# A change to a kernel

A Trainium2 kernel in raw Bass. Each change is traced through the code before it is run; then its result is given, and at the end why.

## The inputs

The reference program's inputs, by name, type and shape:

~~~text
x: float32 [12500, 256]
src: int32 [212500]
dst: int32 [212500]
L0_gnn_W_gcn: float32 [256, 64]
L0_gnn_b_gcn: float32 [64]
L0_gnn_g0: float32 [64]
L0_gnn_beta0: float32 [64]
L0_gnn_W1: float32 [64, 256]
L0_gnn_a_src1: float32 [4, 64]
L0_gnn_a_dst1: float32 [4, 64]
L0_gnn_b1: float32 [256]
L0_gnn_g1: float32 [256]
L0_gnn_beta1: float32 [256]
L0_gnn_W2: float32 [256, 256]
L0_gnn_a_src2: float32 [4, 64]
L0_gnn_a_dst2: float32 [4, 64]
L0_gnn_b2: float32 [256]
L0_gnn_g2: float32 [256]
L0_gnn_beta2: float32 [256]
L0_ffn_gamma: float32 [256]
L0_ffn_beta: float32 [256]
L0_ffn_Wr: float32 [256, 8]
L0_ffn_br: float32 [8]
L0_ffn_W1: float32 [8, 256, 512]
L0_ffn_b1: float32 [8, 512]
L0_ffn_W2: float32 [8, 512, 256]
L0_ffn_b2: float32 [8, 256]
~~~

## The kernel

This version passes the check below. Parts that the changes do not touch are left out, as marked.

~~~python
from contextlib import ExitStack
import concourse.bass as bass
from concourse import mybir
P = 128
F32 = mybir.dt.float32
BF16 = mybir.dt.bfloat16
I32 = mybir.dt.int32
U32 = mybir.dt.uint32
ALU = mybir.AluOpType
ACT = mybir.ActivationFunctionType
AX = mybir.AxisListType.X
MAX = bass.bass_isa.ReduceOp.max
HEADS, HID = 4, 64
FEAT = HEADS * HID
ROW = FEAT + HEADS
WIDE = FEAT + 2 * HEADS
CH = 4
GE = CH * P
RING = 4
# ... lines 20 to 48 left out
class Mem:
# ... lines 50 to 52 left out
    def sb(self, name, shape, dt=F32):
        return self.ctx.enter_context(self.nc.sbuf_tensor(self.stage + name, shape, dt))
    def ps(self, name, shape=(P, 512), dt=F32):
        return self.ctx.enter_context(self.nc.psum_tensor(self.stage + name, list(shape), dt))
# ... lines 57 to 65 left out
class Shapes:
    def __init__(self, n, e, experts, hidden):
# ... lines 68 to 71 left out
        self.NG = -(-e // GE)
        self.LAST = e - (self.NG - 1) * GE
# ... lines 74 to 83 left out
def wait(eng, sem, count):
    if not isinstance(count, int) or count > 0:
        eng.wait_ge(sem, count)
# ... lines 87 to 99 left out
def build_constants(nc, M, K, S):
# ... lines 101 to 103 left out
    count_i = M.sb("count_i", [P, P], I32)
    count = M.sb("count", [P, P])
    part_i = M.sb("part_i", [P, 1], I32)
# ... lines 107 to 109 left out
    K.update(ident=ident, ones=ones, zeros=zeros, count=count, part=part, eps=eps, real=real)
    filled, counted = M.sem("const_filled"), M.sem("const_counted")
    with nc.Block() as block:
# ... lines 113 to 121 left out
        def _(dve):
# ... lines 123 to 126 left out
            dve.tensor_copy(count[:, :], count_i[:, :])
# ... lines 128 to 130 left out
def build_edge_tables(nc, M, K, S, src, dst, mod_rows):
    N, E, NG, NT, GT, LAST = S.N, S.E, S.NG, S.NT, S.GT, S.LAST
    src_t = M.sb("src_t", [P, NG, CH], I32)
    mod_t = M.sb("mod_t", [P, NG, CH])
    win_t = M.sb("win_t", [P, NG, CH])
    first_w = M.sb("first_w", [P, NG], I32)
    in_first = M.sb("in_first", [P, NG])
    in_next = M.sb("in_next", [P, NG])
    spread_ok = M.sb("spread_ok", [1, 1], I32)
    lw = M.sb("lead_w", [GT, NT])
    K.update(src_t=src_t, mod_t=mod_t, win_t=win_t, first_w=first_w, in_first=in_first, in_next=in_next,
# ... lines 142 to 146 left out
    with ExitStack() as scope:
        T = Mem(nc, scope)
        raw_d = T.sb("raw_d", [GT, NT, GE], I32)
        raw_s = T.sb("raw_s", [GT, NT, GE], I32)
        win_i = T.sb("win_i", [GT, NT, GE], I32)
        mod_i = T.sb("mod_i", [GT, NT, GE], I32)
        flat = K["feat"][0:GT, :, :].rearrange("p w f -> p (w f)")
        f_dst, f_src, f_win = [flat[:, n * NT * GE:(n + 1) * NT * GE].rearrange("p (t e) -> p t e", t=NT)
                               for n in range(3)]
        f_mod = T.sb("f_mod", [GT, NT, GE])
        b_mod = T.sb("b_mod", [GT, NT, GE], BF16)
        least = T.sb("least", [GT, NT])
        most = T.sb("most", [GT, NT])
        least_i = T.sb("least_i", [GT, NT], I32)
        lw_i = T.sb("lw_i", [GT, NT], I32)
        lm_i = T.sb("lm_i", [GT, NT], I32)
# ... lines 163 to 168 left out
        nowhere = T.sb("nowhere", [1, GE])
        turn = [T.ps(f"turn{i}") for i in range(2)]
        def rows(x, t, full):
            return x[t * GT * GE:(t * GT + full) * GE].rearrange("(g e) -> g e", e=GE)
        @nc_block(nc)
        def _(block):
            @block.sync
            def _(sp):
                for raw, x, got in ((raw_d, dst, loaded_d), (raw_s, src, loaded_s)):
                    if raw is raw_s:
                        sp.wait_ge(filled, 1)
                    for t in range(NT):
                        full = GT if t < NT - 1 else GT - 1
                        if full:
                            sp.dma_start(raw[0:full, t, :], rows(x, t, full)).then_inc(got, 16)
                    tail = x[(NG - 1) * GE:E].rearrange("(a e) -> a e", a=1)
                    sp.dma_start(raw[GT - 1:GT, NT - 1, 0:LAST], tail).then_inc(got, 16)
                if LAST < GE:
                    before = dst[(NG - 1) * GE - (GE - LAST):(NG - 1) * GE].rearrange("(a e) -> a e", a=1)
                    sp.dma_start(raw_d[GT - 1:GT, NT - 1, LAST:GE], before).then_inc(loaded_d, 16)
# ... lines 189 to 191 left out
                if LAST < GE:
                    sp.dma_start(f_mod[GT - 1:GT, NT - 1, LAST:GE], nowhere[0:1, LAST:GE]).then_inc(padded, 16)
# ... lines 194 to 200 left out
            def _(dve):
                link = Chain(dve, step)
                dve.memset(nowhere[:, :], NOWHERE)
                dve.wait_ge(loaded_d, 16 * (NT - (GT == 1) + 1 + (LAST < GE)))
# ... lines 205 to 219 left out
                dve.tensor_copy(lwb[:, :, :], lw[:, :].unsqueeze(2).to_broadcast([GT, NT, P]))
                dve.tensor_copy(lmb[:, :, :], lm[:, :].unsqueeze(2).to_broadcast([GT, NT, P]))
# ... lines 222 to 228 left out
                for t in range(NT):
                    g = slice(t * GT, (t + 1) * GT)
                    for f, out in ((f_src, src_t), (f_win, win_t), (f_mod, mod_t)):
                        dve.wait_ge(turned, n + 1)
                        v = turn[n % 2][:, 0:CH * GT].rearrange("p (c g) -> p g c", c=CH)
# ... lines 234 to 242 left out
            def _(pe):
                n = 0
                pe.wait_ge(rows_ready, 3)
                if LAST < GE:
                    pe.wait_ge(padded, 16)
                for t in range(NT):
                    for f in (f_src, f_win, f_mod):
                        if n >= 2:
                            pe.wait_ge(taken, n - 1)
                        for c in range(CH):
# ... lines 253 to 271 left out
def build_any_degrees(nc, M, K, S):
# ... lines 273 to 275 left out
    Q = 4 * CH
    with ExitStack() as scope:
        T = Mem(nc, scope)
        cb = T.sb("deg_count", [P, P], BF16)
        mb = T.sb("deg_mod", [P, NG * CH], BF16)
        wb = T.sb("deg_win", [P, NG * CH], BF16)
# ... lines 282 to 284 left out
        acc = T.ps("deg_ps")
        @nc_block(nc)
        def _(block):
            @block.vector
            def _(dve):
                def program(dve):
                    link = Chain(dve, step)
                    dve.memset(zb[:, :], 0.0).then_inc(built, 1)
                    dve.tensor_copy(cb[:, :], K["count"][:, :])
                    dve.tensor_copy(mb[:, :], K["mod_t"][:, :, :].rearrange("p g c -> p (g c)"))
                    link(dve.tensor_copy(wb[:, :], K["win_t"][:, :, :].rearrange("p g c -> p (g c)")))
                    def hots(i, b):
# ... lines 297 to 299 left out
                        dve.tensor_tensor(hot_m[:, b, :, :], cb[:, :].unsqueeze(1).to_broadcast([P, Q, P]),
                                          mb[:, at].unsqueeze(2).to_broadcast([P, Q, P]), ALU.is_equal)
                        dve.tensor_tensor(hot_w[:, b, :, :], cb[:, 0:NW].unsqueeze(1).to_broadcast([P, Q, NW]),
                                          wb[:, at].unsqueeze(2).to_broadcast([P, Q, NW]),
# ... lines 304 to 327 left out
def build_gcn_input(nc, M, K, S, x, W_gcn, mod_rows):
    N, NW, NWP, TAIL, WB, NB, NG = S.N, S.NW, S.NWP, S.TAIL, S.WB, S.NB, S.NG
    EIGHT = 8
# ... lines 331 to 340 left out
    with ExitStack() as scope:
        T = Mem(nc, scope)
        wg = T.sb("w_gcn", [P, 2, HID])
# ... lines 344 to 349 left out
        mods = T.sb("gi_mods", [P, RING, EIGHT, GE], BF16)
        equal = T.sb("gi_equal", [P, MINE, GE], BF16)
        away = T.sb("gi_away", [P, EIGHT - MINE, GE], BF16)
        same = T.sb("gi_same", [P, EIGHT - MINE, GE], BF16)
        less_p = T.sb("gi_less_p", [P, 1])
        ps_t = [T.ps(f"gi_pt{i}") for i in range(2)]
        ps_o = [T.ps(f"gi_po{i}") for i in range(2)]
        @nc_block(nc)
        def _(block):
            @block.sync
            def _(sp):
# ... lines 361 to 367 left out
                def spread(i, c):
# ... lines 369 to 371 left out
                    rows = mod_rows[bass.ds(o * EIGHT, EIGHT), :].rearrange("(a g) e -> a (g e)", a=1)
                    sp.dma_start(mods[:, c, :, :].rearrange("p g e -> p (g e)"),
                                 rows.to_broadcast([P, EIGHT * GE])).then_inc(mods_in[c], 16)
                pace(sp, NO, [(spread, 0)], RING)
            @block.vector
            def _(dve):
# ... lines 378 to 396 left out
                def takes(i, c):
                    for slot in range(2):
# ... lines 399 to 401 left out
                        dve.tensor_scalar(feat[:, bass.ds(w, 1), 0:HID].squeeze(1), ps_o[slot][:, 0:HID],
# ... lines 403 to 414 left out
                if S.LAST < GE:
# ... lines 416 to 445 left out
            def _(pe):
                pe.wait_ge(w_in, 16)
                linear(pe, K, S, 2, stage, ps_t, xt, ps_o, wg, HID, staged, turned, copied, product, placed)
def build_fast_degrees(nc, M, K, S):
    NG, NW, NT, GT = S.NG, S.NW, S.NT, S.GT
# ... lines 451 to 453 left out
    with ExitStack() as scope:
        T = Mem(nc, scope, "fd_")
# ... lines 456 to 458 left out
        rows = T.sb("rows", [GT, NT, 2, P])
        ps_t = [T.ps(f"pt{i}") for i in range(2)]
        acc = T.ps("acc")
        @nc_block(nc)
        def _(block):
            @block.vector
            def _(dve):
                def program(dve):
# ... lines 467 to 469 left out
                    dve.wait_ge(windows, 1)
                    for side, w in enumerate((K["lead_w"], next_w)):
                        dve.tensor_tensor(at[:, :, side, :],
                                          K["count"][0:GT, 0:NW].unsqueeze(1).to_broadcast([GT, NT, NW]),
                                          w[:, :].unsqueeze(2).to_broadcast([GT, NT, NW]), ALU.is_equal)
                    for t in range(NT):
                        dve.wait_ge(turned, t + 1)
                        dve.tensor_copy(rows[:, t, :, :], ps_t[t % 2][0:GT, 0:2 * P].rearrange(
                            "g (s p) -> g s p", s=2)).then_inc(taken, 1)
                    dve.wait_ge(done, 1)
                    dve.tensor_copy(K["deg"][:, :], acc[:, 0:NW])
                when(dve, ok, True, program)
            @block.tensor
            def _(pe):
                def program(pe):
                    pe.wait_ge(masked, 1)
                    for t in range(NT):
                        wait(pe, taken, t - 1)
                        for side in range(2):
                            mm = pe.transpose(ps_t[t % 2][0:GT, side * P:(side + 1) * P],
                                              share[:, side, t * GT:(t + 1) * GT], K["ident"][:, :])
                        mm.then_inc(turned, 1)
                    pe.wait_ge(taken, NT)
                    for t in range(NT):
                        for side in range(2):
                            mm = pe.matmul(acc[:, 0:NW], rows[:, t, side, :], at[:, t, side, :],
                                           start=(t + side == 0), stop=(t == NT - 1 and side == 1))
                    mm.then_inc(done, 1)
                when(pe, ok, True, program)
def build_gcn_table(nc, M, K, S, table):
    NW, WB, NB = S.NW, S.WB, S.NB
    feat = K["feat"]
    dinv = K["dinv"]
    step, rooted, placed, stored = [M.sem("gt_" + n) for n in "step rooted placed stored".split()]
    with nc.Block() as block:
        @block.vector
        def _(dve):
            link = Chain(dve, step)
            link(dve.tensor_scalar(K["deg"][:, :], K["deg"][:, :], 1.0, 1.0, ALU.add, ALU.max))
            dve.wait_ge(rooted, 1)
            link(dve.reciprocal(dinv[:, :], K["deg"][:, :]))
            for b in range(NB):
                v = feat[:, b * WB:(b + 1) * WB, 0:HID]
                dve.tensor_tensor(v, v, dinv[:, b * WB:(b + 1) * WB].unsqueeze(2).to_broadcast([P, WB, HID]),
                                  ALU.mult).then_inc(placed, 1)
        @block.scalar
        def _(act):
            act.wait_ge(step, 1)
            act.activation(K["deg"][:, :], K["deg"][:, :], ACT.Sqrt).then_inc(rooted, 1)
        @block.sync
        def _(sp):
            for b in range(NB):
                sp.wait_ge(placed, b + 1)
                rows = table[b * WB * P:(b + 1) * WB * P, :].rearrange("(w p) f -> p w f", p=P)
                sp.dma_start(rows, feat[:, b * WB:(b + 1) * WB, 0:HID]).then_inc(stored, 16)
            sp.wait_ge(stored, 16 * NB)
def linear(pe, K, S, parts, stage, ps_t, xt, ps_o, weights, width, staged, turned, copied, product, placed):
    def turn(i, c):
        w, slot = 2 * i + c, c % 2
        pe.wait_ge(staged, w + 1)
        wait(pe, copied, w - 1)
        for k in range(parts):
            mm = pe.transpose(ps_t[slot][:, k * P:k * P + P], stage[:, slot, k * P:k * P + P], K["ident"][:, :])
        mm.then_inc(turned, 1)
    def multiply(i, c):
        w, slot = 2 * i + c, c % 2
        pe.wait_ge(copied, w + 1)
        wait(pe, placed, w - 1)
        for k in range(parts):
            mm = pe.matmul(ps_o[slot][:, 0:width], xt[:, slot, k * P:k * P + P], weights[:, k, 0:width],
                           start=(k == 0), stop=(k == parts - 1))
# ... lines 541 to 547 stand in the diff
                 tab=T.sb("tab", [P, RING, 2, 24], BF16), near=T.sb("near", [P, 2, CH, 2 * HEADS]),
# ... lines 549 to 554 stand in the diff
    idx_staged, begun = M.sem(L + "idx_staged"), M.sem(L + "begun")
    rows_in = [M.sem(f"{L}rows_in{j}") for j in range(RING)]
    hot_built, summed, added = M.sem(L + "hot_built"), M.sem(L + "summed"), M.sem(L + "added")
    if gat:
        mod_in = [M.sem(f"{L}mod_in{j}") for j in range(RING)]
        tab_staged, near_made = M.sem(L + "tab_staged"), M.sem(L + "near_made")
        logit_step, weighed, msg_made = M.sem(L + "logit_step"), M.sem(L + "weighed"), M.sem(L + "msg_made")
    rows_used = msg_made if gat else summed
    def gather(pool):
        def group(i, c):
            g = RING * i + c
            pool.wait_ge(idx_staged, g + 1)
            wait(pool, rows_used, g - 3)
            pool.sem_inc(begun, 1)
            for k in range(CH):
                pool.indirect_dma_start(B["rows"][:, c, k, :], None, table,
                                        bass.IndirectOffsetOnAxis(ap=B["idx"][:, c, k:k + 1], axis=0)
                                        ).then_inc(rows_in[c], 16)
        pace(pool, NG, [(group, 0)], RING)
    def send_mods(sp):
        def group(i, c):
            g = RING * i + c
            wait(sp, hot_built, g - 3)
            sp.dma_start(B["mod"][:, c, :], mod_rows[one(g), :].to_broadcast([P, GE])).then_inc(mod_in[c], 16)
        pace(sp, NG, [(group, 0)], RING)
    def act_program(act):
        regs = [act.alloc_register(f"{L}act_w{j}") for j in range(RING)]
        def stage(i, c):
            j, g = c % RING, RING * i + c
            wait(act, rows_in[j], 64 * (i + c // RING))
            act.copy(B["idx"][:, j, :], at1(K["src_t"], g)).then_inc(idx_staged, 1)
            if not gat:
                return
            wait(act, near_made, g - 3)
            if j == 0:
                act.load(regs, K["first_w"][0:1, bass.ds(g, RING)])
            w = act.snap(regs[j], min_val=0, max_val=S.NW - 1)
            for side, mask in enumerate(("in_first", "in_next")):
                ins = act.activation(B["tab"][:, j, side, :], K["tab24"][:, bass.ds(w + side, 1), :].squeeze(1),
                                     ACT.Copy, scale=K[mask][:, one(g)])
            ins.then_inc(tab_staged, 1)
        def weigh(i, c):
# ... lines 597 to 602 stand in the diff
        def look(i, c):
            j, g, b = c % RING, RING * i + c, c % 2
            pe.wait_ge(hot_built, g + 1)
            pe.wait_ge(tab_staged, g + 1)
            wait(pe, logit_step, 4 * (g - 2) + 1)
            for k in range(CH):
                for side in range(2):
                    mm = pe.matmul(B["ps_near"][b][:, 24 * k:24 * k + 24], B["hot_t"][:, j, k * P:(k + 1) * P],
                                   B["tab"][:, j, side, :], start=(side == 0), stop=(side == 1))
            mm.then_inc(near_made, 1)
        def total(i, c):
            j, g, b = c % RING, RING * i + c, c % 2
            if gat:
                pe.wait_ge(msg_made, g + 1)
            else:
                pe.wait_ge(hot_built, g + 1)
                pe.wait_ge(rows_in[j], 64 * (i + c // RING + 1))
            wait(pe, added, g - 1)
            for k in range(CH):
                rhs = B["msg"][:, b, k, :] if gat else B["rows"][:, j, k, :]
                mm = pe.matmul(B["ps_sum"][b][:, 0:width], B["hot"][:, j, k, :], rhs, start=(k == 0),
                               stop=(k == CH - 1))
            mm.then_inc(summed, 1)
        pace(pe, NG, [(total, 1), (look, 3)] if gat else [(total, 0)], RING)
    def dve_program(dve):
        regs = [dve.alloc_register(f"{L}dve_w{j}") for j in range(RING)]
        def add(i, c):
            g, b = RING * i + c, c % 2
            if c % RING == 0:
                dve.load(regs, K["first_w"][0:1, bass.ds(g, RING)])
            w = dve.snap(regs[c % RING], min_val=0, max_val=S.NW - 1)
            dve.wait_ge(summed, g + 1)
            wait(dve, added, g)
            for side, mask in enumerate(("in_first", "in_next")):
                to = feat[:, bass.ds(w + side, 1), 0:width].squeeze(1)
                ins = dve.scalar_tensor_tensor(out=to, in0=B["ps_sum"][b][:, 0:width],
                                               scalar=K[mask][:, one(g)], in1=to, op0=ALU.mult,
                                               op1=ALU.add)
            ins.then_inc(added, 1)
        def hots(i, c):
            j, g = c % RING, RING * i + c
            wait(dve, summed, g - 3)
            if gat:
# ... lines 646 to 652 stand in the diff
            j, g, b = c % RING, RING * i + c, c % 2
            near, logit = B["near"][:, b, :, :], B["logit"][:, b, :, :]
            dve.wait_ge(near_made, g + 1)
            link = Chain(dve, logit_step, 4 * g)
            link(dve.tensor_reduce(near, B["ps_near"][b][:, 0:24 * CH].rearrange("p (c v s) -> p c v s", c=CH, s=3),
                                   AX, ALU.add))
            dve.wait_ge(rows_in[j], 64 * (i + c // RING + 1))
            link(dve.tensor_tensor(logit, B["rows"][:, j, :, FEAT:ROW], near[:, :, 0:HEADS], ALU.add))
            link(dve.scalar_tensor_tensor(out=logit, in0=logit, scalar=SLOPE, in1=logit, op0=ALU.mult, op1=ALU.max))
            dve.tensor_tensor(logit, logit, near[:, :, HEADS:2 * HEADS], ALU.subtract).then_inc(logit_step, 1)
        def messages(i, c):
            j, g, b = c % RING, RING * i + c, c % 2
# ... lines 665 to 671 stand in the diff
    return dict(gather=gather, send_mods=send_mods, act=act_program, pe=pe_program, dve=dve_program)
def general_buffers(T, gat):
    G = dict(rel=T.sb("rel", [P, CH]), win=T.sb("win_now", [P, 1]))
    if gat:
        G.update(relb=T.sb("relb", [P, CH, P]), hot_t=T.sb("hot_tf", [P, GE]), ps_rel=T.ps("ps_rel"),
                 ps_as=T.ps("ps_as"), asb=T.sb("asb", [P, CH, P]), top=T.sb("top", [P, 1]),
                 masked=T.sb("masked", [P, GE]))
    return G
def any_edges(L, M, K, S, B, G, table, width, gat, maxima=False):
    NG, NW = S.NG, S.NW
    feat = K["feat"]
    names = ("step", "rows_in", "spread", "looked", "weighed", "summed", "window", "begun")
    step, rows_in, spread, looked, weighed, summed, window, begun = [M.sem(L + "any_" + n) for n in names]
    STEPS = 5 + 4 * HEADS if maxima else 11 if gat else 4
    rel, win = G["rel"], G["win"]
    def pairs(eng, body):
        with eng.Fori(0, NW) as w:
            with eng.Fori(0, NG) as g:
                body(w, g, w * NG + g)
    def gather(pool):
        def pair(w, g, n):
            pool.wait_ge(step, STEPS * n + 2)
            pool.sem_inc(begun, 1)
            for k in range(CH):
                pool.indirect_dma_start(B["rows"][:, 0, k, :], None, table,
                                        bass.IndirectOffsetOnAxis(ap=B["idx"][:, 0, k:k + 1], axis=0)
                                        ).then_inc(rows_in, 16)
        pairs(pool, pair)
    def act_program(act):
        def pair(w, g, n):
            act.wait_ge(step, STEPS * n + 9)
            act.activation(B["msg"][:, 0, :, FEAT:ROW], B["logit"][:, 0, :, :], ACT.Exp).then_inc(weighed, 1)
        if gat and not maxima:
            pairs(act, pair)
    def pe_program(pe):
        def row_of(ps, cols):
            for k in range(CH):
                mm = pe.matmul(ps[:, k * P:(k + 1) * P], cols[:, k, :], K["ident"][:, :], start=True, stop=True)
            return mm
        def pair(w, g, n):
            if gat:
                pe.wait_ge(step, STEPS * n + 3)
                row_of(G["ps_rel"], G["relb"]).then_inc(spread, 1)
            if maxima:
                for h in range(HEADS):
                    pe.wait_ge(step, STEPS * n + (6 + 4 * h))
                    row_of(G["ps_as"], G["asb"]).then_inc(looked, 1)
                return
            if gat:
                pe.wait_ge(step, STEPS * n + 5)
                for k in range(CH):
                    mm = pe.matmul(B["ps_near"][0][:, 8 * k:8 * k + 8], G["hot_t"][:, k * P:(k + 1) * P],
                                   at1(K["near_tab"], w), start=True, stop=True)
                mm.then_inc(looked, 1)
            pe.wait_ge(step, STEPS * n + (STEPS - 1))
            pe.wait_ge(rows_in, 64 * n + 64)
            for k in range(CH):
                rhs = B["msg"][:, 0, k, :] if gat else B["rows"][:, 0, k, :]
                mm = pe.matmul(B["ps_sum"][0][:, 0:width], B["hot"][:, 0, k, :], rhs, start=(k == 0),
                               stop=(k == CH - 1))
            mm.then_inc(summed, 1)
        pairs(pe, pair)
    def dve_program(dve):
        count = K["count"][:, :].unsqueeze(1).to_broadcast([P, CH, P])
        relc = rel[:, :].unsqueeze(2).to_broadcast([P, CH, P])
        def largest(link, w, n):
            link(dve.tensor_scalar(G["hot_t"][:, :], G["ps_rel"][:, :], K["part"][:, 0:1], None, ALU.is_equal))
            link(dve.tensor_scalar(G["hot_t"][:, :], G["hot_t"][:, :], 1.0, 1.0e30, ALU.subtract, ALU.mult))
            dve.wait_ge(rows_in, 64 * n + 64)
            for h in range(HEADS):
                a_s = B["rows"][:, 0, :, FEAT + h:FEAT + h + 1].to_broadcast([P, CH, P])
                link(dve.tensor_copy(G["asb"][:, :, :], a_s))
                dve.wait_ge(looked, HEADS * n + (h + 1))
                link(dve.tensor_tensor(G["masked"][:, :], G["ps_as"][:, :], G["hot_t"][:, :], ALU.add))
                link(dve.tensor_reduce(G["top"][:, :], G["masked"][:, :], AX, ALU.max))
                to = K["shift_src"][:, one(w), h:h + 1].squeeze(1)
                link(dve.tensor_tensor(to, to, G["top"][:, :], ALU.max))
        def sums(link, w, n):
            link(dve.tensor_tensor(B["hot"][:, 0, :, :], count, relc, ALU.is_equal))
            if gat:
                near = B["ps_near"][0][:, 0:8 * CH].rearrange("p (c v) -> p c v", c=CH)
                logit = B["logit"][:, 0, :, :]
                dve.wait_ge(spread, n + 1)
                link(dve.tensor_scalar(G["hot_t"][:, :], G["ps_rel"][:, :], K["part"][:, 0:1], None,
                                       ALU.is_equal))
                dve.wait_ge(looked, n + 1)
                dve.wait_ge(rows_in, 64 * n + 64)
                link(dve.tensor_tensor(logit, B["rows"][:, 0, :, FEAT:ROW], near[:, :, 0:HEADS], ALU.add))
                link(dve.scalar_tensor_tensor(out=logit, in0=logit, scalar=SLOPE, in1=logit, op0=ALU.mult,
                                              op1=ALU.max))
                link(dve.tensor_tensor(logit, logit, near[:, :, HEADS:2 * HEADS], ALU.subtract))
                link(dve.tensor_scalar(logit, logit, 0.0, None, ALU.min))
                dve.wait_ge(weighed, n + 1)
                out = B["msg"][:, 0, :, 0:FEAT].rearrange("p c (h f) -> p c h f", h=HEADS)
                rows = B["rows"][:, 0, :, 0:FEAT].rearrange("p c (h f) -> p c h f", h=HEADS)
                link(dve.tensor_tensor(out, rows, B["msg"][:, 0, :, FEAT:ROW].unsqueeze(3).to_broadcast(
                    [P, CH, HEADS, HID]), ALU.mult))
            dve.wait_ge(summed, n + 1)
            to = feat[:, one(w), 0:width].squeeze(1)
            link(dve.tensor_tensor(to, to, B["ps_sum"][0][:, 0:width], ALU.add))
        dve.memset(win[:, :], -1.0).then_inc(window, 1)
        with dve.Fori(0, NW) as w:
            dve.wait_ge(window, w + 1)
            dve.tensor_scalar(win[:, :], win[:, :], 1.0, None, ALU.add).then_inc(window, 1)
            with dve.Fori(0, NG) as g:
                n = w * NG + g
                link = Chain(dve, step, STEPS * n)
                dve.wait_ge(window, w + 2)
                dve.tensor_copy(B["idx"][:, 0, :], at1(K["src_t"], g))
                link(dve.tensor_scalar(rel[:, :], at1(K["win_t"], g), win[:, 0:1], float(P), ALU.subtract,
                                       ALU.mult))
                link(dve.tensor_tensor(rel[:, :], rel[:, :], at1(K["mod_t"], g), ALU.add))
                if gat:
                    link(dve.tensor_copy(G["relb"][:, :, :], relc))
                if maxima:
                    dve.wait_ge(spread, n + 1)
                    largest(link, w, n)
                else:
                    sums(link, w, n)
    return dict(gather=gather, act=act_program, pe=pe_program, dve=dve_program)
def build_edges(nc, L, M, K, S, table, mod_rows, width, gat, flag):
    with ExitStack() as scope:
# ... lines 794 to 799 stand in the diff
        def either(eng, one_way, other_way):
            ok = eng.value_load(flag[0:1, 0:1], min_val=0, max_val=1)
            with eng.If(ok != 0):
                one_way(eng)
            if other_way:
                with eng.Else():
                    other_way(eng)
        with nc.Block() as block:
            @block.gpsimd
            def _(pool):
                either(pool, fast["gather"], slow["gather"])
            @block.scalar
            def _(act):
                either(act, fast["act"], slow["act"] if gat else None)
            @block.tensor
            def _(pe):
# ... lines 816 to 826 stand in the diff
                def _(sp):
                    either(sp, fast["send_mods"], None)
def build_attention(nc, L, M, K, S, table):
    NW, NWP, NG = S.NW, S.NWP, S.NG
    feat = K["feat"]
    step, ranged, all_max, selfed = M.sem(L + "att_step"), M.sem(L + "att_ranged"), M.sem(L + "att_max"), M.sem(L + "att_self")
    shift, near = K["shift_src"], K["near_tab"]
    flag = M.sb(L + "flag", [1, 1], I32)
    a_s = feat[:, :, FEAT:ROW]
    a_d = feat[:, :, ROW:WIDE]
    with ExitStack() as scope:
        T = Mem(nc, scope, L + "att_")
        own = T.sb("own_range", [P, 2 * HEADS])
        all_ = T.sb("all_range", [P, 2 * HEADS])
        least = T.sb("least_as", [P, HEADS])
        span = T.sb("span", [P, HEADS])
        widest = T.sb("widest_span", [P, 1])
        okf = T.sb("ok_f", [1, 2])
        with nc.Block() as block:
            @block.gpsimd
            def _(pool):
                pool.wait_ge(ranged, 1)
                pool.partition_all_reduce(all_[:, :], own[:, :], P, MAX).then_inc(all_max, 1)
            @block.vector
            def _(dve):
                link = Chain(dve, step)
                by_head = feat[:, 0:NW, FEAT:ROW].rearrange("p w h -> p h w")
                dve.tensor_reduce(own[:, 0:HEADS], by_head, AX, ALU.max)
                link(dve.tensor_reduce(least[:, :], by_head, AX, ALU.min))
                dve.tensor_scalar(own[:, HEADS:2 * HEADS], least[:, :], -1.0, None, ALU.mult).then_inc(ranged, 1)
                dve.wait_ge(all_max, 1)
                dve.tensor_copy(shift[:, :, :], all_[:, 0:HEADS].unsqueeze(1).to_broadcast([P, NWP, HEADS]))
                link(dve.tensor_tensor(span[:, :], all_[:, 0:HEADS], all_[:, HEADS:2 * HEADS], ALU.add))
                dve.tensor_copy(okf[:, 1:2], K["spread_ok"][:, :])
                link(dve.tensor_reduce(widest[:, :], span[:, :], AX, ALU.max))
                link(dve.tensor_scalar(okf[:, 0:1], widest[0:1, :], SAFE, None, ALU.is_le))
                dve.tensor_tensor(flag[:, :], okf[:, 0:1], okf[:, 1:2], ALU.mult)
    with ExitStack() as scope:
        T = Mem(nc, scope, L + "att_")
        B = dict(idx=T.sb("idx", [P, 1, CH], I32), rows=T.sb("rows", [P, 1, CH, ROW]))
        G = general_buffers(T, True)
        own_max = any_edges(L + "max_", M, K, S, B, G, table, ROW, True, maxima=True)
        begun = M.sem(L + "att_begun")
        with nc.Block() as block:
            @block.gpsimd
            def _(pool):
                when(pool, flag, False, own_max["gather"])
            @block.tensor
            def _(pe):
                when(pe, flag, False, own_max["pe"])
            @block.vector
            def _(dve):
                def program(dve):
                    dve.tensor_copy(shift[:, 0:NW, :], feat[:, 0:NW, FEAT:ROW]).then_inc(begun, 1)
                    dve.wait_ge(begun, 1)
                    own_max["dve"](dve)
                when(dve, flag, False, program)
    with ExitStack() as scope:
        T = Mem(nc, scope, L + "att_")
        own_l = T.sb("own_logit", [P, NWP, HEADS])
        own_w = T.sb("own_weight", [P, NWP, HEADS])
        rest = T.sb("tab_rest", [P, NWP, 2 * HEADS])
        part = K["tab24"][:, :, :].rearrange("p w (v s) -> p w v s", s=3)
        with nc.Block() as block:
            @block.scalar
            def _(act):
                act.wait_ge(step, 9)
                act.activation(own_w[:, :, :], own_l[:, :, :], ACT.Exp).then_inc(selfed, 1)
            @block.vector
            def _(dve):
                link = Chain(dve, step, 4)
# ... lines 898 to 914 left out
def build_batch_norm(nc, L, M, K, S, F, bias, gamma, beta, gat):
    N, NW, WB, NB = S.N, S.NW, S.WB, S.NB
# ... lines 917 to 924 left out
    with ExitStack() as scope:
        T = Mem(nc, scope, L)
# ... lines 927 to 933 left out
        ps_m, ps_v = T.ps("ps_mean"), T.ps("ps_var")
        def batch(b):
            return feat[:, bass.ds(b * WB, WB), 0:F]
        def every(v):
            return v[:, :].unsqueeze(1).to_broadcast([P, WB, F])
# ... lines 939 to 941 left out
        def total(dve, out, ps):
            return dve.tensor_reduce(out, ps[:, 0:Q * F].rearrange("p (q f) -> p f q", q=Q), AX, ALU.add)
        with nc.Block() as block:
            @block.sync
            def _(sp):
                for to, x in ((bias_b, bias), (scale, gamma), (offset, beta)):
                    sp.dma_start(to[:, 0:F], x.rearrange("(a f) -> a f", a=1).to_broadcast([P, F])
                                 ).then_inc(params, 16)
            @block.vector
            def _(dve):
                dve.wait_ge(params, 48)
                if gat:
                    dve.reciprocal(rec[:, :, :], feat[:, 0:NW, FEAT:ROW]).then_inc(rec_made, 1)
                    dve.wait_ge(rec_made, 1)
                STEPS = 0 if gat else 2
                with dve.Fori(0, NB) as b:
                    if gat:
                        v = batch(b).rearrange("p w (h f) -> p w h f", h=HEADS)
                        dve.tensor_tensor(v, v, rec[:, bass.ds(b * WB, WB), :].unsqueeze(3).to_broadcast(
                            [P, WB, HEADS, HID]), ALU.mult).then_inc(shaped, 1)
                    else:
                        chain = Chain(dve, step, STEPS * b)
                        chain(dve.tensor_tensor(batch(b), batch(b), K["dinv"][:, bass.ds(b * WB, WB)].unsqueeze(
                            2).to_broadcast([P, WB, F]), ALU.mult))
# ... lines 966 to 972 left out
                if gat:
# ... lines 974 to 1017 left out
            def _(pe):
                for n, (ps, done) in enumerate(((ps_m, meaned), (ps_v, varied))):
                    pe.matmul(ps[:, 0:Q * F], K["zeros"][:, 0:P], K["zeros"][:, 0:Q * F], start=True, stop=False)
                    def add_pairs(i, c):
                        b = 2 * i + c
                        pe.wait_ge(paired, n * NB + b + 1)
                        for j in range(0, HALF, Q):
                            mm = pe.matmul(ps[:, 0:Q * F], K["ones"][:, :],
# ... lines 1026 to 1029 left out
                    pe.matmul(ps[:, 0:Q * F], K["zeros"][:, 0:P], K["zeros"][:, 0:Q * F], start=False, stop=True
                              ).then_inc(done, 1)
def build_gat_input(nc, L, M, K, S, F, elu, W, a_src, a_dst, table):
    NW, WB, NB = S.NW, S.WB, S.NB
# ... lines 1034 to 1040 left out
    with ExitStack() as scope:
        T = Mem(nc, scope, L)
# ... lines 1043 to 1051 left out
        ps_t = [T.ps(f"pt{i}") for i in range(2)]
        ps_o = [T.ps(f"po{i}") for i in range(2)]
        ps_w, ps_a = T.ps("pw"), T.ps("pa")
        with nc.Block() as block:
            @block.sync
            def _(sp):
                sp.dma_start(w[0:KF, :, 0:FEAT], W.rearrange("(k p) f -> p k f", p=KF)).then_inc(w_in, 16)
                sp.wait_ge(cleared, 1)
                with nc.allow_non_contiguous_dma(reason="a head's 64 values down the partitions"):
                    for h in range(HEADS):
                        rows = slice(HID * (h % 2), HID * (h % 2) + HID)
                        for q, a in enumerate((a_src, a_dst)):
                            col = q * HEADS + h
                            sp.dma_start(heads[rows, h // 2, col:col + 1],
                                         a[h:h + 1, :].rearrange("a f -> f a")).then_inc(w_in, 16)
                for b in range(NB):
                    sp.wait_ge(placed, (b + 1) * WB)
                    rows = table[b * WB * P:(b + 1) * WB * P, :].rearrange("(w p) f -> p w f", p=P)
                    sp.dma_start(rows, feat[:, b * WB:(b + 1) * WB, 0:ROW]).then_inc(stored, 16)
# ... lines 1071 to 1114 left out
            def _(act):
                def expo(i, c):
# ... lines 1117 to 1119 left out
                    act.activation(ex[:, slot, :], clp[:, slot, :], ACT.Exp).then_inc(exped, 1)
# ... lines 1121 to 1149 left out
def build_gnn(nc, M, K, S, x, src, dst, W_gcn, gcn, gats):
    mod_rows = nc.dram_tensor("mod_rows", (S.NG, GE), BF16).ap()
    table0 = nc.dram_tensor("gcn_table", (S.NW * P, HID), F32).ap()
# ... lines 1153 to 1155 left out
    with ExitStack() as scope:
        T = Mem(nc, scope)
# ... lines 1158 to 1170 left out
        build_edges(nc, "gcn_", T, K, S, table0, mod_rows, HID, False, K["spread_ok"])
        build_batch_norm(nc, "gcn_", T, K, S, HID, *gcn, gat=False)
        Mem.clear_signals(nc)
        for n, (W, a_src, a_dst, bias, gamma, beta) in enumerate(gats):
            L = f"gat{n}_"
            table = nc.dram_tensor(L + "table", (S.NW * P, ROW), F32).ap()
            build_gat_input(nc, L, T, K, S, W.shape[0], n > 0, W, a_src, a_dst, table)
            flag = build_attention(nc, L, T, K, S, table)
            build_edges(nc, L, T, K, S, table, mod_rows, ROW, True, flag)
            build_batch_norm(nc, L, T, K, S, FEAT, bias, gamma, beta, gat=True)
            Mem.clear_signals(nc)
def build_ffn_input(nc, M, K, S, x, gamma, beta, Wr, br, xn_rows):
    N, NW, WB, NB, TAIL, EX = S.N, S.NW, S.WB, S.NB, S.TAIL, S.EX
# ... lines 1184 to 1190 left out
    with ExitStack() as scope:
        T = Mem(nc, scope, "ffi_")
# ... lines 1193 to 1201 left out
        ps_t = [T.ps(f"pt{i}") for i in range(2)]
        ps_l = [T.ps(f"pl{i}") for i in range(2)]
        def body(b):
            return feat[:, b * WB:(b + 1) * WB, 0:FEAT]
        def every(v):
            return v[:, :].unsqueeze(1).to_broadcast([P, WB, v.shape[1]])
# ... lines 1208 to 1212 left out
        with nc.Block() as block:
            @block.sync
            def _(sp):
                for to, v in ((gm, gamma), (bt, beta), (brb, br)):
                    sp.dma_start(to[:, :], v.rearrange("(a f) -> a f", a=1).to_broadcast(
# ... lines 1218 to 1227 left out
                def store(b):
                    sp.wait_ge(staged, b + 1)
                    rows = xn_rows[b * WB * P:(b + 1) * WB * P, :].rearrange("(w p) f -> p w f", p=P)
                    sp.dma_start(rows, z[:, b % Z, :, :]).then_inc(stored[b % Z], 16)
# ... lines 1232 to 1293 left out
            def _(act):
                def expo(b):
# ... lines 1296 to 1301 left out
                    act.activation(zb, zb, ACT.Exp, scale=-1.0).then_inc(exped, 1)
# ... lines 1303 to 1336 left out
def build_routing(nc, M, K, S, W1):
# ... lines 1338 to 1343 left out
    with ExitStack() as scope:
        T = Mem(nc, scope, "route_")
        hots = [T.sb(f"hot{n}", [P, NW, EX]) for n in range(2)]
# ... lines 1347 to 1349 left out
        num_i, num, num_b = T.sb("num_i", [P, NUM], I32), T.sb("num", [P, NUM]), T.sb("num_b", [P, NUM], BF16)
        tri = T.sb("tri", [P, P])
        both = T.sb("both", [P, NW, EX])
# ... lines 1353 to 1358 left out
        tok_i, base = T.sb("tok_i", [P, EX], I32), T.sb("base", [P, EX])
        past, which = T.sb("past", [1, NS, EX - 1]), T.sb("which", [1, NS])
        slot_f, slot_i = T.sb("slot_f", [P, NW, 2]), T.sb("slot_i", [P, NW, 2], I32)
        chunk_i, place_i = T.sb("chunk_i", [P, NW, 2], I32), T.sb("place_i", [P, NW, 2], I32)
        chunk, place = T.sb("chunk", [P, NW, 2]), T.sb("place", [P, NW, 2])
        hot = T.sb("hot", [P, RING, 2, P], BF16)
# ... lines 1365 to 1369 left out
        ps_own = [T.ps(f"own{i}") for i in range(2)]
        ps_pre = [T.ps(f"pre{i}") for i in range(2)]
        ps_p, ps_w = T.ps("p"), T.ps("w")
        def half(v, i):
            return v[:, i * HALF:(i + 1) * HALF, :]
        def halves(ps, i):
            return ps[i][:, 0:HALF * EX].rearrange("p (w e) -> p w e", e=EX)
        def choose(dve, link):
            lg, eq, score = K["logits"], slot, picked
            def by_expert(v):
                return v.unsqueeze(2).to_broadcast([P, NW, EX])
            count8 = K["count"][:, 0:EX].unsqueeze(1).to_broadcast([P, NW, EX])
            for n, hot in enumerate(hots):
# ... lines 1383 to 1387 left out
                link(dve.tensor_tensor(hot[:, :, :], score[:, :, :], by_expert(first[:, :]), ALU.is_equal))
                if n == 0:
                    link(dve.scalar_tensor_tensor(out=lg[:, :, :], in0=hot[:, :, :], scalar=-1.0e30,
# ... lines 1391 to 1396 left out
        with nc.Block() as block:
            @block.scalar
            def _(act):
                act.wait_ge(apart, 1)
                act.activation(ge[:, :], diff[:, :], ACT.Exp).then_inc(weighed, 1)
                def scales(i, b):
                    w = RING * i + b
                    act.wait_ge(matched, w + 1)
                    act.activation(hot_p[:, b, :, :], hot[:, b, :, :], ACT.Copy, scale=K["part"][:, 0:1])
                    for n in range(2):
                        ins = act.activation(hot_w[:, b, n, :], hot[:, b, n, :], ACT.Copy,
# ... lines 1408 to 1420 left out
            def _(pe):
# ... lines 1422 to 1428 left out
                for ps in (ps_p, ps_w):
                    pe.matmul(ps[:, 0:NS], K["zeros"][:, 0:P], K["zeros"][:, 0:NS], start=True, stop=False)
# ... lines 1431 to 1437 left out
                for ps in (ps_p, ps_w):
                    mm = pe.matmul(ps[:, 0:NS], K["zeros"][:, 0:P], K["zeros"][:, 0:NS], start=False, stop=True)
                mm.then_inc(token_in, 1)
            @block.vector
            def _(dve):
                link = Chain(dve, step)
                choose(dve, link)
                dve.tensor_scalar(tri[:, :], K["count"][:, :], K["part"][:, 0:1], None, ALU.is_gt).then_inc(tri_in, 1)
# ... lines 1446 to 1473 left out
                dve.tensor_tensor(past[:, :, :], num[0:1, 0:NS].unsqueeze(2).to_broadcast([1, NS, EX - 1]),
                                  end[0:1, 0:EX - 1].unsqueeze(1).to_broadcast([1, NS, EX - 1]), ALU.is_ge)
# ... lines 1476 to 1483 left out
                link(dve.tensor_tensor(slot[:, :, :], slot[:, :, :],
                                       base[:, :].unsqueeze(1).to_broadcast([P, NW, EX]), ALU.add))
# ... lines 1486 to 1493 left out
                def marks(i, b):
                    w = RING * i + b
                    wait(dve, used, w - (RING - 1))
                    for n in range(2):
                        at = at1(place, w)[:, n:n + 1]
                        dve.tensor_scalar(hot[:, b, n, :], num_b[:, 0:P], at, None, ALU.is_equal)
# ... lines 1500 to 1518 left out
def build_experts(nc, M, K, S, b1, W2, b2, xn_rows, y_rows):
    EX, HD, NS = S.EX, S.HD, S.NS
    HB = HD // P
    with ExitStack() as scope:
        T = Mem(nc, scope, "ffn_")
# ... lines 1524 to 1528 left out
        idx = T.sb("idx", [P, RING], I32)
        row = T.sb("row", [P, RING], I32)
# ... lines 1531 to 1534 left out
        ps_t = [T.ps(f"pt{i}") for i in range(2)]
        ps_h = [T.ps(f"ph{i}") for i in range(2)]
        ps_y = [T.ps(f"py{i}") for i in range(2)]
        names = "w2_in b1_in b1_turned b1_got staged begun turned fed up acted down rowed placed".split()
        (w2_in, b1_in, b1_turned, b1_got, staged, begun, turned, fed, up, acted, down,
# ... lines 1540 to 1542 left out
        with nc.Block() as block:
            @block.sync
            def _(sp):
                sp.dma_start(b1r[:, :], b1.rearrange("e (k p) -> (e k) p", p=P)).then_inc(b1_in, 16)
                for e in range(EX):
                    sp.dma_start(w2[:, e, :, :], W2[e].rearrange("(k p) f -> p k f", p=P)).then_inc(w2_in, 16)
                    sp.dma_start(b2b[:, e, :], b2[e:e + 1, :].to_broadcast([P, FEAT])).then_inc(w2_in, 16)
            @block.gpsimd
            def _(pool):
                def gather(i, c):
# ... lines 1553 to 1555 left out
                    pool.sem_inc(begun, 1)
                    pool.indirect_dma_start(xg[:, j, :], None, xn_rows,
                                            bass.IndirectOffsetOnAxis(ap=idx[:, j:j + 1], axis=0)
                                            ).then_inc(gathered[j], 16)
                def scatter(i, c):
# ... lines 1561 to 1563 left out
                    pool.sem_inc(begun, 1)
# ... lines 1565 to 1608 left out
            def _(act):
                def stage(i, c):
                    j, s = c % RING, RING * i + c
                    wait(act, gathered[j], 16 * (i + c // RING))
                    act.copy(idx[:, j:j + 1], K["token_of"][:, one(s)]).then_inc(staged, 1)
# ... lines 1614 to 1656 left out
def build_combine(nc, M, K, S, y_rows, out):
# ... lines 1658 to 1662 left out
    with ExitStack() as scope:
        T = Mem(nc, scope, "mix_")
        rows = T.sb("rows", [P, RING, 2, 2, FEAT])
        with nc.Block() as block:
            @block.sync
            def _(sp):
                def load(i, c):
                    t = RING * i + c
                    wait(sp, added, 2 * (t - (RING - 1)))
                    for n in range(2):
                        sp.dma_start(rows[:, c, n, :, :], y_rows[bass.ds(n * NW * P + t * 2 * P, 2 * P), :].rearrange(
# ... lines 1674 to 1676 left out
            def _(dve):
                def mix(i, c):
                    t = RING * i + c
                    dve.wait_ge(loaded[c], 32 * (i + 1))
                    for n, done in enumerate((joined, added)):
                        for j in range(2):
# ... lines 1683 to 1686 left out
                            dve.scalar_tensor_tensor(out=v, in0=rows[:, c, n, j, :],
                                                     scalar=K[f"weight{n + 1}"][:, one(w)], in1=v,
# ... lines 1689 to 1700 left out
def build(nc, x, src, dst, gnn, ffn, out):
    W_gcn, b_gcn, g0, beta0, W1, a_src1, a_dst1, b1, g1, beta1, W2, a_src2, a_dst2, b2, g2, beta2 = gnn
    gamma, beta, Wr, br, F1, c1, F2, c2 = ffn
    S = Shapes(x.shape[0], src.shape[0], Wr.shape[1], F1.shape[2])
    xn_rows = nc.dram_tensor("xn_rows", (S.NW * P, FEAT), F32).ap()
    y_rows = nc.dram_tensor("y_rows", ((2 * S.NW + S.NS) * P, FEAT), F32).ap()
    with ExitStack() as ctx:
        M, K = Mem(nc, ctx), {}
        build_gnn(nc, M, K, S, x, src, dst, W_gcn, (b_gcn, g0, beta0),
                  [(W1, a_src1, a_dst1, b1, g1, beta1), (W2, a_src2, a_dst2, b2, g2, beta2)])
        K["token_of"] = M.sb("token_of", [P, S.NS], I32)
        K["row_of"] = M.sb("row_of", [P, S.NS], I32)
        K["expert_of"] = M.sb("expert_of", [1, S.NS], I32)
        for n in (1, 2):
            K[f"weight{n}"] = M.sb(f"weight{n}", [P, S.NW])
# ... lines 1716 to 1744 left out
~~~

## The check

Each version is built for the chip and then run in the instruction-level simulator with its race detector on. The run must end, and the outputs must be finite and agree with the reference within bounds. A version can fail by a data race, a semaphore race, a deadlock, NaN or inf, wrong values, a read of memory that it has not written, or a refusal by the build. The simulator fills memory that was never written with NaN and refuses most reads of bytes that still belong to an earlier tile. The race detector takes semaphore waits and drains, with what follows from them, as order. Queue order serves between TensorE's matmuls and transposes, except in the row-tile case below; on another engine it does not order a compute instruction's write after an earlier compute instruction's read, whatever the distance. It also counts as data races, when nothing orders them, two engines on one PSUM bank and 32-partition quadrant, reads included; two matmuls from different row tiles of one tiling mode into one bank and quadrant; and two Pool instructions in which different Q7 cores both read or both write the same 16 partitions, the cores being counted from each operand's start partition. A wait on an engine's compute instruction covers its earlier compute instructions. Most reads of SBUF or PSUM bytes last written under another tensor's name are refused, padding included.

## Change 1, to the kernel above

~~~diff
--- before.py
+++ after.py
@@ -541,7 +541,7 @@
         mm.then_inc(product, 1)
     pace(pe, S.NW, [(turn, 1), (multiply, 0)])
 def edge_buffers(T, width, gat):
-    B = dict(idx=T.sb("idx", [P, RING, CH], I32), rows=T.sb("rows", [P, RING, CH, width]),
+    B = dict(count=T.ps("count", (P, P)), idx=T.sb("idx", [P, RING, CH], I32), rows=T.sb("rows", [P, RING, CH, width]),
              hot=T.sb("hot", [P, RING, CH, P]), ps_sum=[T.ps(f"ps_sum{i}") for i in range(2)])
     if gat:
         B.update(mod=T.sb("mod", [P, RING, GE], BF16), hot_t=T.sb("hot_t", [P, RING, GE], BF16),
@@ -549,6 +549,8 @@
                  logit=T.sb("logit", [P, 2, CH, HEADS]), msg=T.sb("msg", [P, 2, CH, ROW]),
                  ps_near=[T.ps(f"ps_near{i}") for i in range(2)])
     return B
+def weights(B, b):
+    return B["weight"][b][:, 0:CH * HEADS].rearrange("p (c h) -> p c h", c=CH)
 def fast_edges(L, M, K, S, B, table, mod_rows, width, gat):
     NG = S.NG
     feat = K["feat"]
@@ -597,6 +599,7 @@
             g = RING * i + c
             act.wait_ge(logit_step, 4 * g + 4)
             wait(act, summed, g - 1)
+            act.activation(weights(B, c % 2), B["logit"][:, c % 2, :, :], ACT.Exp)
             act.activation(B["msg"][:, c % 2, :, FEAT:ROW], B["logit"][:, c % 2, :, :], ACT.Exp).then_inc(weighed, 1)
         pace(act, NG, [(weigh, 2), (stage, RING + 2)] if gat else [(stage, RING)], RING)
     def pe_program(pe):
@@ -646,7 +649,7 @@
                 wait(dve, near_made, g - 3)
                 dve.wait_ge(mod_in[j], 16 * (i + c // RING + 1))
                 dve.tensor_scalar(B["hot_t"][:, j, :], B["mod"][:, j, :], K["part"][:, 0:1], None, ALU.is_equal)
-            dve.tensor_tensor(B["hot"][:, j, :, :], K["count"][:, :].unsqueeze(1).to_broadcast([P, CH, P]),
+            dve.tensor_tensor(B["hot"][:, j, :, :], B["count"][:, :].unsqueeze(1).to_broadcast([P, CH, P]),
                               at1(K["mod_t"], g).unsqueeze(2).to_broadcast([P, CH, P]),
                               ALU.is_equal).then_inc(hot_built, 1)
         def logits(i, c):
@@ -665,7 +668,7 @@
             dve.wait_ge(weighed, g + 1)
             rows = B["rows"][:, j, :, 0:FEAT].rearrange("p c (h f) -> p c h f", h=HEADS)
             out = B["msg"][:, b, :, 0:FEAT].rearrange("p c (h f) -> p c h f", h=HEADS)
-            w = B["msg"][:, b, :, FEAT:ROW].unsqueeze(3).to_broadcast([P, CH, HEADS, HID])
+            w = weights(B, b).unsqueeze(3).to_broadcast([P, CH, HEADS, HID])
             dve.tensor_tensor(out, rows, w, ALU.mult).then_inc(msg_made, 1)
         steps = [(messages, 1), (add, -1), (logits, 2), (hots, 3)] if gat else [(add, 0), (hots, 3)]
         pace(dve, NG, steps, RING)
@@ -794,6 +797,8 @@
         T = Mem(nc, scope, L)
         B = edge_buffers(T, width, gat)
         G = general_buffers(T, gat)
+        if gat:
+            B["weight"] = [G["ps_rel"], G["ps_as"]]
         fast = fast_edges(L, M, K, S, B, table, mod_rows, width, gat)
         slow = any_edges(L, M, K, S, B, G, table, width, gat)
         begun = M.sem(L + "self_messages")
@@ -816,11 +821,13 @@
                 either(pe, fast["pe"], slow["pe"])
             @block.vector
             def _(dve):
+                dve.tensor_copy(B["count"][:, :], K["count"][:, :]).then_inc(begun, 1)
+                dve.wait_ge(begun, 1)
                 if gat:
                     body = K["feat"][:, 0:S.NW, 0:FEAT].rearrange("p w (h f) -> p w h f", h=HEADS)
                     dve.tensor_tensor(body, body, K["feat"][:, 0:S.NW, FEAT:ROW].unsqueeze(3).to_broadcast(
                         [P, S.NW, HEADS, HID]), ALU.mult).then_inc(begun, 1)
-                    dve.wait_ge(begun, 1)
+                    dve.wait_ge(begun, 2)
                 either(dve, fast["dve"], slow["dve"])
             if gat:
                 @block.sync
~~~

### Trace

1. The hunks in order.
- `edge_buffers`: a new PSUM tensor `count`, shape (128, 128) fp32, in both GCN and GAT calls.
- New helper `weights(B, b)`: columns 0:16 of `B["weight"][b]`, viewed as [128, 4, 4].
- `weigh`: a second Exp on ScalarE, written to `weights(B, c % 2)` in PSUM, with no increment, ahead of the existing Exp that raises `weighed`.
- `hots`: the first input of the `is_equal` moves from SBUF `K["count"]` to PSUM `B["count"]`.
- `messages`: `w` is read from `weights(B, b)` instead of `msg[..., FEAT:ROW]`.
- `build_edges`: `B["weight"] = [G["ps_rel"], G["ps_as"]]`.
- VectorE block: a copy of `K["count"]` into `B["count"]` raising `begun`, a wait for 1, and the later wait raised from 1 to 2.

2. PSUM space. Does the GAT scope still fit in 8 banks? `count` takes 128 × 4 = 512 bytes, `ps_sum` 2 × 2048, `ps_near` 2 × 2048, `ps_rel` and `ps_as` 2048 each. In bytes: 512 + 6 × 2048 = 12800, against 16384 per partition; in whole banks, 7 of 8. The GCN scope holds 512 + 4096 bytes. Whether the outer scope of `build_gnn` keeps a PSUM tensor alive lies in lines left out. On the printed lines the total fits with one bank spare.

3. Bank placement. `count` is allocated first and is a quarter of a bank. Could `ps_sum0` start at byte 512 and share a bank with it? Then the matmul into `ps_sum[b][:, 0:260]` could overlap a VectorE read of `count`. How the raw allocator aligns a tensor is not printed and the Trainium skill does not say. Every other printed `ps` call uses the full 512 columns, so the code gives no example. The point stays open and carries no verdict.

4. Operand legality. The Trainium skill, page "PSUM — Partial Sum Buffer", states that VectorE and ScalarE may write PSUM with 4-byte dtypes and that a VectorE instruction may take at most one tensor input from PSUM. The copy and the new Exp both write fp32. In `hots` the inputs are `B["count"]` (PSUM) and `K["mod_t"]` (SBUF). In `messages` they are `rows` (SBUF) and `w` (PSUM). One PSUM input each, all starting at partition 0. Both are legal.

5. Who writes `count` before it is read? `dve.tensor_copy(B["count"]...).then_inc(begun, 1)` is followed by `dve.wait_ge(begun, 1)`, before `either(dve, ...)` reaches `hots`. All 128 × 128 elements are written under that name. Only VectorE touches this tensor. The values 0..127 are copied fp32 to fp32, so `hot` is unchanged.

6. The semaphore `begun` in `build_edges` is `L + "self_messages"`, distinct from the `L + "begun"` of `fast_edges`. GCN: 0 to 1, wait 1. GAT: copy gives 1, wait 1, the scaling of `body` is issued only after that wait and gives 2, wait 2. Each wait can be met by one increment only. The wait for 2 still holds `add` behind the write of `feat`.

7. Read after write on the weights. Group g uses b = c % 2, and RING = 4 is even, so b = g % 2: even groups in `ps_rel`, odd in `ps_as`. `messages(g)` waits `weighed >= g + 1`. That increment sits on the second Exp, and a wait on a compute instruction covers the engine's earlier compute instructions, the new Exp included. For g = 0: Exp writes `ps_rel[:, 0:16]`, `weighed` = 1, VectorE reads those 16 columns. Writer and reader use the same view, and the input `logit[:, c % 2]` is the same, so the numbers equal the old ones.

8. Write after read and bank conflict. Can `weigh(g)` write the bank while `messages(g - 2)` still reads it? `weigh` has `wait(act, summed, g - 1)`. `summed >= g - 1` means `total(g - 2)` is complete, and `total(g - 2)` began with `pe.wait_ge(msg_made, g - 1)`, raised by the multiply in `messages(g - 2)`.
- g = 0, 1: counts -1 and 0, no earlier reader of either bank.
- g = 2: `summed >= 1`, `total(0)` done, `msg_made >= 1`, the read of `ps_rel` by `messages(0)` is over.
- g = 7: `summed >= 6` covers `messages(5)` on `ps_as`.
- g = NG - 1: `summed >= NG - 2` covers `messages(NG - 3)`.
`messages(g - 1)` reads the other tensor, a separate full-bank tensor if step 3 resolves to aligned banks. The chain through `summed` closes the suspicion.

9. Write after write on ScalarE. The new Exp of group g overwrites that of g - 2. The chain of step 8 runs back through `messages(g - 2)`, which waited `weighed >= g - 1`, so the earlier write is complete.

10. The new read of `logit`. It follows `act.wait_ge(logit_step, 4 * g + 4)`, so the subtraction is done. The overwrite by `logits(g + 2)` is ordered in the passing code against the second Exp, whose only signal is `weighed`; a wait on it covers the first Exp too. The two neighbouring Exps both read `logit` and write different tensors, so nothing passes between them.

11. Is `msg[..., FEAT:ROW]` still safe for TensorE? The second Exp still writes it, `messages(g)` still waits on `weighed`, and `total(g)` waits on `msg_made >= g + 1`. The denominators reach the matmul as before.

12. Sharing `ps_rel` and `ps_as` with the slow path. Every engine branches on the same `flag`, so TensorE's `row_of` matmuls and the new Exp never run in one execution of the block. In the fast path TensorE writes only `ps_near` and `ps_sum`. In the slow path `row_of` uses `start=True`, and `sums` still reads SBUF `K["count"]`. The names are unchanged, so no read falls under a foreign name.

13. Deadlock. The only added waits are VectorE waiting on its own preceding instruction. No pace offset and no cross-engine count changes, so no new cycle forms.

14. Weighing. No fault follows from the printed lines. The riskiest new access is the ScalarE write into `weights(B, c % 2)` against the VectorE read two groups earlier, closed by `wait(act, summed, g - 1)` through `msg_made`. The remaining risk is the placement of the 512-byte `count` tensor in step 3, which would show as a bank conflict or a build refusal, and a possible outer PSUM tensor in step 2. The forecast is that the version passes.

Verdict before the run: it passes the check (chance of passing: 77 in 100).

### Result

The version passed the check. It also gave the right result on a Trainium2 chip.

## Why change 1 passed

A near version failed with a data race:

~~~text
PsumBankConflict: PSUM bank conflict (core 0): Activation WRITE(gat0_side) and the earlier DVE READ(gat0_side) both use PSUM bank 0, partitions 0-31, and nothing orders them: the earlier instruction is DVE instruction #2105 and engine Activation is only synchronized with DVE instructions through #2103.
Prior Instruction I-4337 : DVE TensorTensor out=[dt.float32@gat0_hot_set+512:[[2048, 128], [1, 512]]] in=[dt.float32@gat0_side_set:[[512, 128], [0, 4], [1, 128]], dt.float32@mod_t_set+4:[[1664, 128], [1, 4], [0, 128]]] op=AluOpType.is_equal  update:S[gat0_hot_built]++1
[cut]
~~~

From that version to this one (the hunks that bear on the fault; 2 others are left out):

~~~diff
--- before.py
+++ after.py
@@ -542,14 +542,14 @@
     pace(pe, S.NW, [(turn, 1), (multiply, 0)])
 def edge_buffers(T, width, gat):
-    side = T.ps("side")
-    B = dict(count=side[:, 0:P], idx=T.sb("idx", [P, RING, CH], I32), rows=T.sb("rows", [P, RING, CH, width]),
+    B = dict(count=T.ps("count", (P, P)), idx=T.sb("idx", [P, RING, CH], I32), rows=T.sb("rows", [P, RING, CH, width]),
              hot=T.sb("hot", [P, RING, CH, P]), ps_sum=[T.ps(f"ps_sum{i}") for i in range(2)])
     if gat:
-        B.update(weight=side[:, P:P + 2 * CH * HEADS].rearrange("p (b c h) -> p b c h", b=2, c=CH),
-                 mod=T.sb("mod", [P, RING, GE], BF16), hot_t=T.sb("hot_t", [P, RING, GE], BF16),
+        B.update(mod=T.sb("mod", [P, RING, GE], BF16), hot_t=T.sb("hot_t", [P, RING, GE], BF16),
                  tab=T.sb("tab", [P, RING, 2, 24], BF16), near=T.sb("near", [P, 2, CH, 2 * HEADS]),
                  logit=T.sb("logit", [P, 2, CH, HEADS]), msg=T.sb("msg", [P, 2, CH, ROW]),
                  ps_near=[T.ps(f"ps_near{i}") for i in range(2)])
     return B
+def weights(B, b):
+    return B["weight"][b][:, 0:CH * HEADS].rearrange("p (c h) -> p c h", c=CH)
 def fast_edges(L, M, K, S, B, table, mod_rows, width, gat):
     NG = S.NG
@@ -600,5 +600,5 @@
             act.wait_ge(logit_step, 4 * g + 4)
             wait(act, summed, g - 1)
-            act.activation(B["weight"][:, c % 2, :, :], B["logit"][:, c % 2, :, :], ACT.Exp)
+            act.activation(weights(B, c % 2), B["logit"][:, c % 2, :, :], ACT.Exp)
             act.activation(B["msg"][:, c % 2, :, FEAT:ROW], B["logit"][:, c % 2, :, :], ACT.Exp).then_inc(weighed, 1)
         pace(act, NG, [(weigh, 2), (stage, RING + 2)] if gat else [(stage, RING)], RING)
@@ -650,5 +650,5 @@
                 dve.wait_ge(mod_in[j], 16 * (i + c // RING + 1))
                 dve.tensor_scalar(B["hot_t"][:, j, :], B["mod"][:, j, :], K["part"][:, 0:1], None, ALU.is_equal)
-            dve.tensor_tensor(B["hot"][:, j, :, :], B["count"].unsqueeze(1).to_broadcast([P, CH, P]),
+            dve.tensor_tensor(B["hot"][:, j, :, :], B["count"][:, :].unsqueeze(1).to_broadcast([P, CH, P]),
                               at1(K["mod_t"], g).unsqueeze(2).to_broadcast([P, CH, P]),
                               ALU.is_equal).then_inc(hot_built, 1)
@@ -798,4 +798,6 @@
         B = edge_buffers(T, width, gat)
         G = general_buffers(T, gat)
+        if gat:
+            B["weight"] = [G["ps_rel"], G["ps_as"]]
         fast = fast_edges(L, M, K, S, B, table, mod_rows, width, gat)
         slow = any_edges(L, M, K, S, B, G, table, width, gat)
~~~

The rule comes from the Trainium skill, page "PSUM — Partial Sum Buffer": two engines collide on one bank and quadrant even at different columns. The message agrees.

The near version put `count=side[:, 0:P]` and both weight slots into one tensor, `side`. The message names I-4337, the `is_equal` of `hots`, as the reader of `gat0_side`. The ScalarE writer is cut off; it is likely the new Exp, the only ScalarE write to `side`. `act.wait_ge(logit_step, 4 * g + 4)` is likely what covers VectorE through #2103, and the read is #2105. No byte is shared, only bank 0.

The passing version separates the users. `T.ps("count", (P, P))` is touched by VectorE alone, so `hots` needs no order against ScalarE. `B["weight"] = [G["ps_rel"], G["ps_as"]]` gives even and odd groups a 512-column tensor each, apart from `count`.

Reuse of a weight bank is ordered by `wait(act, summed, g - 1)`. It follows `total(g - 2)`, which waited for `msg_made >= g - 1`. The read is held by `dve.wait_ge(weighed, g + 1)`. The allocator's alignment is not printed. The simulator reported no conflict, and the chip run separately gave the right result.

The trace in hindsight. What decided it is that `count` has a tensor of its own, apart from the weight slots; the chain of step 8, from `summed` through `msg_made`, stands in the near version too. The trace never set the new Exp against the `hots` read of `count`, the near version's pair; step 5, "Only VectorE touches this tensor", covers it only together with the placement that step 3 left open. The result settles step 2, since the build found space, and shows no conflict between `count` and `ps_sum0` in this run; the alignment rule itself stays unprinted. Step 2 rested on left-out lines and step 3 on the allocator, which is not printed, and both said so. Step 10 rested, without saying so, on `pace`, which is left out, to place `messages(g)` before `logits(g + 2)`.

To carry over. When a change moves operands into PSUM, list for each bank every engine that touches it, read-only constants included, and find a wait for each pair of engines; disjoint columns do not separate them. A PSUM buffer that ScalarE fills while VectorE reads the other slot in the same quadrant needs a bank per slot or a wait between the two.
